# A change to a kernel

A Trainium2 kernel in raw Bass. Each change is traced through the code before it is run; then its result is given, and at the end why.

## The inputs

The reference program's inputs, by name, type and shape:

~~~text
x: float32 [2, 1024, 256]
ctx_1024: float32 [2, 77, 256]
mask_BxS2_bk0: bool [2, 77]
g_xattn: float32 [1]
g_ffn: float32 [1]
L0_xattn_W: float32 [256, 256]
L0_xattn_b: float32 [256]
L0_ffn_w_router: float32 [256, 8]
L0_ffn_fc1_w: float32 [8, 256, 512]
L0_ffn_fc2_w: float32 [8, 256, 256]
L0_ffn_gate_w: float32 [256, 512]
L0_ffn_up_w: float32 [256, 512]
L0_ffn_down_w: float32 [512, 256]
~~~

## The kernel

This version passes the check below. Parts that the changes do not touch are left out, as marked.

~~~python
import concourse.bass as bass
from concourse import mybir
from contextlib import ExitStack
F32 = mybir.dt.float32
F32R = mybir.dt.float32r
BF16 = mybir.dt.bfloat16
I32 = mybir.dt.int32
U8 = mybir.dt.uint8
ALU = mybir.AluOpType
ACT = mybir.ActivationFunctionType
X = mybir.AxisListType.X
P = 128
B, S, D = 2, 1024, 256
J = 77
E, I = 8, 256
F = 512
TOK = B * S
NT = TOK // P
TB = S // P
NG = 8
GT = NT // NG
GN = GT * P
K = D // P
# ... lines 24 to 26 left out
ST = SN // P
UNITS = NS * FC
REGION = TOK + P
PAD_ROW = E * REGION
ROW = D + 4
N_TILES = (2 * TOK + E * (P - 1)) // P
NOWHERE = 1.0e6
BIG = 1.0e30
EPS = 1e-5
SCH = 6
WCH = 3 * E
CHUNKS = SCH + WCH
# ... lines 39 to 46 stand in the diff
    parts = nc.dram_tensor("parts", [2 * TOK, D], F32).ap()
    x_v = x.rearrange("b (p t) d -> b p t d", t=TB)
    out_v = out.rearrange("b (p t) d -> b p t d", t=TB)
    parts_v = parts.rearrange("(k b p t) d -> k b p t d", k=2, b=B, t=TB)
    with ExitStack() as ctx:
        here = [16640]
        def at_byte(name, shape, dt, byte):
            return nc.alloc_sbuf_tensor_at(name, shape, dt, offset=byte)
        def sb(name, shape, dt=F32):
            n = 1
            for d in shape[1:]:
                n *= d
            n *= 2 if dt is BF16 else 1 if dt is U8 else 4
            h = at_byte(name, shape, dt, here[0])
            here[0] += (n + 31) // 32 * 32
            return h
        def sem(name):
            return ctx.enter_context(nc.semaphore(name))
# ... lines 65 to 73 left out
        hrows = sb("hrows", [P, NT, ROW])
# ... lines 75 to 86 left out
        xp = [at_byte(f"xp{i}", [P, K, GN], F32, a1 + 8192 + 2048 * i) for i in range(2)]
        wt = at_byte("wt", [P, K, D], F32, a1 + 12288)
        y_sb_ = at_byte("y_ctx", [J, B, D], F32, a1 + 14336)
        yT = at_byte("yT", [P, K, B * J], F32, a1 + 16384)
        yp = at_byte("yp", [P, K, B * J], F32, a1 + 17664)
        a2 = a1 + 18944
        s_in = [at_byte(f"s_in{i}", [P, GT, J], F32, a2 + 640 * i) for i in range(2)]
        eT = [at_byte(f"eT{i}", [J, GN], F32, a2 + 1280 + 1024 * i) for i in range(2)]
# ... lines 95 to 106 stand in the diff
        m_xt_lo = at_byte("m_xt_lo", [P, 2, D], F32R, ht_hi_at + 2048)
        y_out = at_byte("y_out", [P, SLOTS, D], F32, ht_hi_at + 4096)
        low_buf = at_byte("low_buf", [P, NT, D], F32, sw_at)
        high_buf = at_byte("high_buf", [P, NT, D], F32, ht_lo_at)
        ident = sb("ident", [P, P])
        ones = sb("ones", [P, P], BF16)
        before = sb("before", [P, P], BF16)
# ... lines 114 to 118 left out
        tgh = sb("tgh", [P, 2])
# ... lines 120 to 133 left out
        s_inv = sb("s_inv", [P, NT])
        s_coef = sb("s_coef", [P, NT])
        pick = sb("pick", [P, NT, E], BF16)
        mx = sb("mx", [P, 2, NT])
        idx = sb("idx", [P, 2, NT])
# ... lines 139 to 146 stand in the diff
        e9 = sb("e9", [P, E + 1])
        down3 = sb("down3", [P, SLOTS])
        cnt = sb("cnt", [P, E])
        cnti = sb("cnti", [P, 3, E], I32)
        cum = sb("cum", [P, 5, E])
# ... lines 152 to 163 left out
        assert here[0] <= 229376, here[0]
        bank = [ctx.enter_context(nc.psum_tensor(f"bank{i}", [P, 512], F32)) for i in range(8)]
        GU = ((bank[0], bank[1]), (bank[2], bank[3]))
        BD = (bank[4], bank[7])
        BP = (bank[1], bank[7])
# ... lines 169 to 175 stand in the diff
        s = {n: sem(n) for n in names}
        x_in = [sem(f"x_in{g}") for g in range(NG)]
        small_in, wt_in, yT_in, y_in, mask_in = (sem(n) for n in ("small_in", "wt_in", "yT_in", "y_in", "mask_in"))
        chunk_in = [sem(f"chunk_in{i}") for i in range(CHUNKS // 2)]
        tile_in = [sem(f"tile_in{i}") for i in range(SLOTS)]
# ... lines 181 to 183 left out
        def after(eng, name, value):
            if not (isinstance(value, int) and value <= 0):
                eng.wait_ge(s[name], value)
# ... lines 187 to 189 left out
        def bc_mid(ap, n):
            return ap.unsqueeze(1).broadcast_to([ap.shape[0], n, ap.shape[1]])
        def bc_last(ap, n):
            return ap.unsqueeze(2).broadcast_to([ap.shape[0], ap.shape[1], n])
        def at(t3, i):
            return t3[:, bass.ds(i, 1), :].rearrange("p a d -> p (a d)")
        def batch_of(g):
            return g // (NG // B)
        def chunk_bufs(i):
            c = ORDER[i]
            raw_, hi_, lo_ = (sw_raw, sw_hi, sw_lo) if c < SCH else (ew_raw, ew_hi, ew_lo)
# ... lines 201 to 209 stand in the diff
            eng.tensor_tensor(out=lo_, in0=raw_, in1=hi_.bitcast(F32), op=ALU.subtract)\
                .then_inc(s["chunk_lp" if by_pool(i) else "chunk_lv"], 1)
        block = ctx.enter_context(nc.Block())
        @block.sync
        def _(sp):
            def load_x(g):
                b, t = g // (NG // B), GT * (g % (NG // B))
# ... lines 217 to 224 stand in the diff
                c = ORDER[i]
                to = sw_raw[:, c:c + 2, :] if c < SCH else ew_raw[:, c - SCH:c - SCH + 2, :]
                sp.dma_start(to, chunks[c:c + 2].rearrange("c p n -> p c n")).then_inc(chunk_in[i // 2], 16)
            after(sp, "const_r", 6)
            sp.dma_start(rows[PAD_ROW:PAD_ROW + P, :], pad_rows[:]).then_inc(s["pads"], 16)
            after(sp, "tb", 2)
            for e in range(E):
                c = sp.value_load(cnti[0:1, 0, e:e + 1], min_val=0, max_val=TOK)
                sp.dma_start(rows[bass.ds(c + e * REGION, P), :], pad_rows[:]).then_inc(s["pads"], 16)
            after(sp, "pads", 16 * (E + 1))
            after(sp, "scattered", 16 * 2 * NT)
            after(sp, "tiles_known", 3)
            def load_tile(t, p):
# ... lines 238 to 240 left out
                sp.dma_start(hrows[:, p, :], rows[bass.ds(off, P), :]).then_inc(tile_in[p], 16)
# ... lines 242 to 249 left out
            for part, landed, buf in ((0, low_in, low_buf), (1, high_in, high_buf)):
# ... lines 251 to 253 left out
                for p in range(SLOTS):
                    sp.wait_ge(part_out[p], n[p])
# ... lines 256 to 263 left out
        def _(pool):
# ... lines 265 to 278 left out
            def rstd_first(g0, g1):
                pool.wait_ge(s["mean1"], g1)
                rstd("1", slice(GT * g0, GT * g1), ve1, mv1, nm1, rs1).then_inc(s["rstd1"], g1 - g0)
            def norm_first(g):
                after(pool, "rstd1", g + 1)
                after(pool, "xt_ps", g - 1)
                for j in range(GT):
                    i = GT * g + j
                    pool.tensor_scalar(xn[g % 2][:, j, :], acc[:, i, :], nm1[:, i:i + 1], rs1[:, i:i + 1],
                                       ALU.add, ALU.mult).then_inc(s["xn_ready"], 1)
            def rstd_second(g):
                pool.wait_ge(s["mean2"], g + 1)
                sl = slice(GT * g, GT * g + GT)
                rstd("2", sl, ve2, mv2, nm2, rs2).then_inc(s["pow2"], 1)
                pool.wait_ge(s["pow2"], g + 1)
                pool.tensor_tensor(out=nb2[:, sl], in0=nm2[:, sl], in1=rs2[:, sl], op=ALU.mult).then_inc(s["rstd2"], 1)
# ... lines 295 to 297 left out
            pool.memset(ones[:], 1.0).then_inc(s["const_c"], 1)
# ... lines 299 to 304 left out
                                                 (down3, -1, SLOTS, SLOTS - 1, 0)):
                pool.iota(t_[:], pattern=[[step_, n_]], base=base_, channel_multiplier=by_row,
                          allow_small_or_imprecise_dtypes=True).then_inc(s["const_c"], 1)
            pool.iota(hrows[:, :, D].rearrange("p (b t) -> p b t", b=B), pattern=[[S, B], [1, TB]], base=0,
                      channel_multiplier=TB, allow_small_or_imprecise_dtypes=True).then_inc(s["const_r"], 1)
# ... lines 310 to 317 stand in the diff
                    norm_first(t + 1)
# ... lines 319 to 339 stand in the diff
                pool.indirect_dma_start(
                    out=parts, out_offset=bass.IndirectOffsetOnAxis(ap=dst[p][:, 0:1], axis=0),
                    in_=y_out[:, p, :], in_offset=None, bounds_check=2 * TOK - 1, oob_is_err=False,
                ).then_inc(part_out[p], 16)
# ... lines 344 to 349 left out
        def _(a):
# ... lines 351 to 355 left out
            def cut_hi(i):
                a.wait_ge(chunk_in[i // 2], 16)
                if i == IN_A:
                    after(a, "mt_ps", NG)
                if i == CHUNKS - 4:
                    after(a, "tiles_known", 3)
                hi(chunk_bufs(i)[1], chunk_bufs(i)[0], "chunk_h")
            a.wait_ge(small_in, 16)
            a.activation(tg[:], sm[:, 0:2], ACT.Tanh).then_inc(s["tanh_g"], 1)
            hi(wr[:, :, 0:E], wr_raw, "wr_h")
            def context_relu():
                after(a, "yp_ps", 1)
                for o in range(K):
                    a.activation(yp[:, o, :], bank[7][:, o * B * J:(o + 1) * B * J], ACT.Relu, bias=bcol[:, o:o + 1])\
                        .then_inc(s["yp_r"], 1)
            def copy_xt(g):
                after(a, "xt_ps", g + 1)
                after(a, "xp_ps", K * (g - 1))
                hi(xt[g % 2][:], bank[0][:], "xt")
            def project_relu(g):
                after(a, "sc_ps", g - 1)
                for o in range(K):
                    after(a, "xp_ps", K * g + o + 1)
                    a.activation(xp[g % 2][:, o, :], BP[o][:, 0:GN], ACT.Relu, bias=bcol[:, o:o + 1])\
                        .then_inc(s["xp"], 1)
            def softmax_exp(g):
                after(a, "sc_max", g + 1)
                for j in range(GT):
                    i = GT * g + j
                    a.activation(s_in[g % 2][:, j, :], s_in[g % 2][:, j, :], ACT.Exp, bias=s_max[:, i:i + 1],
                                 accum_out=s_sum[:, i:i + 1]).then_inc(s["sc_exp"], 1)
            def copy_eT(g):
                after(a, "eT_ps", g + 1)
                after(a, "mt_ps", g - 1)
                hi(eT[g % 2][:], bank[3][0:J, 0:GN], "eT")
            def norm_second(g):
                after(a, "rstd2", g + 1)
                for j in range(GT):
                    i = GT * g + j
                    a.activation(hrows[:, i, 0:D], acc[:, i, :], ACT.Identity, bias=nb2[:, i:i + 1],
                                 scale=rs2[:, i:i + 1]).then_inc(s["h_ready"], 1)
            def turn_h(g):
                after(a, "hT_ps", g + 1)
                hi(ht_hi[:, :, g * GN:(g + 1) * GN], bank[5][:].rearrange("p (k n) -> p k n", k=K), "ht_h")
            def silu(n):
                after(a, "gate_ps", n + 1)
                after(a, "act_l", n - 1)
                a.activation(act[:, n % 2, :], GU[n % 2][0][:], ACT.Silu).then_inc(s["sil"], 1)
            def silu_hi(n):
# ... lines 405 to 449 stand in the diff
                hi(m_xt_hi[:, p, :], M_X[p][:, 0:D], "xT_h")
            def m_silu(t, p):
                after(a, "h1_ps", t + 1)
                after(a, "aT_ps", t - 1)
# ... lines 454 to 496 left out
        def _(v):
            TT, TS, STT = v.tensor_tensor, v.tensor_scalar, v.scalar_tensor_tensor
            def lo(out_, in_, hi_, name):
                return TT(out_, in_, hi_.bitcast(F32), ALU.subtract).then_inc(s[name], 1)
            def stats_first(g):
# ... lines 502 to 505 left out
                for j in range(GT):
                    ins = v.bn_aggr(mv1[:, GT * g + j, :], st1[:, GT * g + j, :])
                ins.then_inc(s["mean1"], 1)
            def softmax_in(g):
                after(v, "sc_ps", g + 1)
                after(v, "eT_ps", g - 1)
                TT(s_in[g % 2][:], bank[2][:, 0:GT * J].rearrange("p (t j) -> p t j", t=GT),
                   bc_mid(mbias[:, batch_of(g), :], GT), ALU.add).then_inc(s["sc_in"], 1)
                after(v, "sc_in", g + 1)
                v.tensor_reduce(s_max[:, GT * g:GT * g + GT], s_in[g % 2][:], X, ALU.max, negate=True)\
                    .then_inc(s["sc_max"], 1)
            def softmax_out(g):
                sl = slice(GT * g, GT * g + GT)
                after(v, "sc_exp", GT * (g + 1))
                v.reciprocal(s_inv[:, sl], s_sum[:, sl]).then_inc(s["s_inv"], 1)
                after(v, "s_inv", g + 1)
                TS(s_coef[:, sl], s_inv[:, sl], tg[:, 0:1], None, ALU.mult).then_inc(s["coef"], 1)
            def residual(g):
                after(v, "mt_ps", g + 1)
                after(v, "coef", g + 1)
                for j in range(GT):
                    i = GT * g + j
                    STT(out=acc[:, i, :], in0=bank[4][:, j * D:j * D + D], scalar=s_coef[:, i:i + 1], in1=acc[:, i, :],
                        op0=ALU.mult, op1=ALU.add).then_inc(s["resid"], 1)
            def stats_second(g):
                for j in range(GT):
                    after(v, "resid", GT * g + j + 1)
                    v.bn_stats(st2[:, GT * g + j, :], acc[:, GT * g + j, :]).then_inc(s["stats2"], 1)
                after(v, "stats2", GT * g + GT)
                for j in range(GT):
                    ins = v.bn_aggr(mv2[:, GT * g + j, :], st2[:, GT * g + j, :])
                ins.then_inc(s["mean2"], 1)
            def turn_h(g):
                after(v, "ht_h", g + 1)
                sl = slice(g * GN, (g + 1) * GN)
                lo(ht_lo[:, :, sl], bank[5][:].rearrange("p (k n) -> p k n", k=K), ht_hi[:, :, sl], "ht_l")
            def product(n):
                after(v, "sil", n + 1)
                after(v, "up_ps", n + 1)
                TT(act[:, n % 2, :], act[:, n % 2, :], GU[n % 2][1][:], ALU.mult).then_inc(s["prod"], 1)
            def product_lo(n):
                after(v, "act_h", n + 1)
                after(v, "dn_ps", n - 1)
                lo(act_lo[:, n % 2, :], act[:, n % 2, :], act_hi[:, n % 2, :], "act_l")
            def add_down(g):
                after(v, "dn_ps", FC * g + FC)
                for j in range(ST):
                    i = ST * g + j
                    STT(out=acc[:, i, :], in0=BD[j // 2][:, (j % 2) * D:(j % 2) * D + D], scalar=tg[:, 1:2],
                        in1=acc[:, i, :], op0=ALU.mult, op1=ALU.add).then_inc(s["dn_added"], 1)
            stats_first(0)
            stats_first(1)
            v.wait_ge(mask_in, 16)
            TS(mbias[:], mrow[:], -BIG, None, ALU.mult).then_inc(s["mask_b"], 1)
            after(v, "wr_h", 1)
            lo(wr[:, :, E:2 * E], wr_raw, wr[:, :, 0:E], "wr_l")
# ... lines 562 to 646 stand in the diff
            then(TS(cnti[:, 1, :], cnt[:], float(P - 1), None, ALU.add), "tb")
            then(TS(cnti[:, 2, :], cnti[:, 1, :], 7, None, ALU.arith_shift_right), "tb")
            then(v.tensor_copy(cum[:, 0, :], cnti[:, 2, :]), "tb")
            product(6)
            for i, d in enumerate((1, 2, 4)):
                v.tensor_copy(cum[:, i + 1, 0:d], cum[:, i, 0:d]).then_inc(s["tb"], 1)
                n["tb"] += 1
                then(TT(cum[:, i + 1, d:E], cum[:, i, d:E], cum[:, i, 0:E - d], ALU.add), "tb")
            for k in range(2):
                TS(turns_f[:, k, :], down3[:], cum[:, 3, E - 2 + k:E - 1 + k], None, ALU.add).then_inc(s["tb"], 1)
            n["tb"] += 2
            product_lo(6)
            v.wait_ge(s["tb"], n["tb"])
            then(v.tensor_copy(turns_i[:], turns_f[:]), "tb")
            TS(turns_n[:], turns_i[:], 2, 4, ALU.arith_shift_right, ALU.logical_shift_left).then_inc(s["tiles_known"], 1)
            then(TT(cmp9[:, :, 0:E], bc_mid(cum[:, 3, :], N_TILES), bc_last(tix[:], E), ALU.is_le), "tb")
            then(v.tensor_reduce(t_exp[:], cmp9[:, :, 0:E], X, ALU.add), "tb")
            TS(t_w[:], t_exp[:], float(E - 1), None, ALU.min).then_inc(s["tiles_known"], 1)
# ... lines 665 to 667 left out
            v.memset(cmp9b[:, :, E], float(PAD_ROW)).then_inc(s["tb"], 1)
            n["tb"] += 1
            then(STT(out=cmp9b[:, :, 0:E], in0=bc_last(tix[:], E), scalar=float(P), in1=bc_mid(cum[:, 2, :], N_TILES),
                     op0=ALU.mult, op1=ALU.add), "tb")
            product_lo(7)
            then(TT(cmp9[:], bc_mid(e9[:], N_TILES), bc_last(t_exp[:], E + 1), ALU.is_equal), "tb")
# ... lines 674 to 686 stand in the diff
            def m_dst(t, i, turns):
                v.wait_ge(tile_in[i], 16 * turns)
                TS(dst_tmp[:, bass.ds(t, 1)], hrows[:, i, D + 1:D + 2], t_exp[:, bass.ds(t, 1)], float(TOK),
                   ALU.not_equal, ALU.mult).then_inc(s["dst_t"], 1)
                after(v, "dst_t", t + 1)
                TT(dstf[:, bass.ds(t, 1)], dst_tmp[:, bass.ds(t, 1)], hrows[:, i, D:D + 1], ALU.add)\
                    .then_inc(s["dst_f"], 1)
                STT(out=w_t[:, bass.ds(t, 1)], in0=dst_tmp[:, bass.ds(t, 1)], scalar=hrows[:, i, D + 3:D + 4],
                    in1=hrows[:, i, D + 2:D + 3], op0=ALU.mult, op1=ALU.add).then_inc(s["w_f"], 1)
            def m_index(t, i, turns):
# ... lines 697 to 699 left out
                v.tensor_copy(dst[i][:], dstf[:, bass.ds(t, 1)]).then_inc(s["dst_i"], 1)
            def m_prod(t, p):
                after(v, "m_sil", t + 1)
                TT(act[:, p, 0:I], act[:, p, 0:I], M_H[p][:, I:2 * I], ALU.mult).then_inc(s["m_prod"], 1)
# ... lines 704 to 739 left out
            for g in range(NS):
                sl = slice(ST * g, ST * g + ST)
                v.wait_ge(low_in[g], 16)
                TT(acc[:, sl, :], acc[:, sl, :], low_buf[:, sl, :], ALU.add).then_inc(s["low_added"], 1)
            for g in range(NS):
                sl = slice(ST * g, ST * g + ST)
# ... lines 746 to 749 left out
        def _(pe):
            both = lambda h, l, *ix: (h[ix], l[ix])
            full_ = slice(None)
            def mm3(ps, lhs, rhs, n, first=True, last=True, lone=True):
                i, total, ins = 0, 3 * n, None
                for k in range(n):
                    (lh, ll), (rh, rl) = lhs(k), rhs(k)
                    for a, b in ((lh, rh), (lh, rl), (ll, rh)):
                        ins = pe.matmul(ps, a, b, start=first and i == 0, stop=last and i == total - 1,
                                        skip_group_check=not lone)
# ... lines 760 to 763 left out
            for o in range(K):
                for k in range(K):
                    ins = pe.matmul(bank[7][:, o * B * J:(o + 1) * B * J], wt[:, k, o * P:o * P + P], yT[:, k, :],
# ... lines 767 to 769 left out
            def turn_x(g):
                after(pe, "xn_ready", GT * (g + 1))
                after(pe, "xt", g)
                for k in range(K):
                    for j in range(GT):
                        ins = pe.transpose(bank[0][:, k * GN + j * P:k * GN + j * P + P],
                                           xn[g % 2][:, j, k * P:(k + 1) * P], ident[:])
                ins.then_inc(s["xt_ps"], 1)
            def project(g):
                after(pe, "xt", g + 1)
                after(pe, "xp", K * g)
                for o in range(K):
                    for k in range(K):
                        ins = pe.matmul(BP[o][:, 0:GN], wt[:, k, o * P:o * P + P], xt[g % 2][:, k, :],
                                        start=k == 0, stop=k == K - 1)
                    ins.then_inc(s["xp_ps"], 1)
            def scores(g):
                after(pe, "xp", K * (g + 1))
                after(pe, "sc_in", g)
                b = batch_of(g)
                for j in range(GT):
                    for k in range(K):
                        ins = pe.matmul(bank[2][:, j * J:(j + 1) * J], xp[g % 2][:, k, j * P:j * P + P],
                                        yp[:, k, b * J:(b + 1) * J], start=k == 0, stop=k == K - 1)
                ins.then_inc(s["sc_ps"], 1)
            def turn_e(g):
                after(pe, "sc_exp", GT * (g + 1))
                after(pe, "eT", g)
                for j in range(GT):
                    ins = pe.transpose(bank[3][0:J, j * P:(j + 1) * P], s_in[g % 2][:, j, :], ident[:])
                ins.then_inc(s["eT_ps"], 1)
            def matched(g):
                after(pe, "eT", g + 1)
                after(pe, "resid", GT * g)
                b = batch_of(g)
                for j in range(GT):
                    ins = pe.matmul(bank[4][:, j * D:j * D + D], eT[g % 2][:, j * P:j * P + P], y_sb_[:, b, :],
                                    start=True, stop=True)
                ins.then_inc(s["mt_ps"], 1)
            def turn_h(g):
                after(pe, "h_ready", GT * (g + 1))
                after(pe, "ht_l", g)
                for k in range(K):
                    for j in range(GT):
                        ins = pe.transpose(bank[5][:, k * GN + j * P:k * GN + j * P + P],
                                           hrows[:, GT * g + j, k * P:(k + 1) * P], ident[:])
                ins.then_inc(s["hT_ps"], 1)
            def router(g):
                after(pe, "ht_l", g + 1)
                for j in range(GT):
                    i = GT * g + j
                    at_ = i * 2 * E
                    for k in range(K):
                        pe.matmul(bank[6][:, at_:at_ + 2 * E], ht_hi[:, k, i * P:(i + 1) * P], wr[:, k, :],
                                  start=k == 0, stop=False, skip_group_check=True)
# ... lines 825 to 853 stand in the diff
                for j in range(ST):
                    ins = mm3(BD[j // 2][:, (j % 2) * D:(j % 2) * D + D],
                              lambda k: both(act_hi, act_lo, full_, n % 2, slice(j * P, j * P + P)),
# ... lines 857 to 898 stand in the diff
                for k in range(K):
                    ins = pe.transpose(M_X[p][:, k * P:(k + 1) * P], hrows[:, i, k * P:(k + 1) * P], ident[:])
                ins.then_inc(s["xT_ps"], 1)
            def expert_of(t):
                return nc.values_load(t_w[0:1, bass.ds(t, 1)], engines=(mybir.EngineType.PE,), min_val=0,
# ... lines 904 to 911 left out
            def m_turn_a(t, p):
                after(pe, "m_prod", t + 1)
                after(pe, "aT_l", t - 1)
                for k in range(K):
                    ins = pe.transpose(M_A[p][:, k * P:(k + 1) * P], act[:, p, k * P:(k + 1) * P], ident[:])
                ins.then_inc(s["aT_ps"], 1)
            def m_down(t, p, e):
                after(pe, "aT_l", t + 1)
                after(pe, "y_sb", t - 1)
                mm3(M_Y[p][:, 0:D], lambda k: both(act_hi, act_lo, full_, p, slice(k * P, k * P + P)),
                    lambda k: weights(e, 2, k * D, k * D + D), K).then_inc(s["y2_ps"], 1)
# ... lines 923 to 930 left out
            after(pe, "tiles_known", 3)
# ... lines 932 to 957 left out
            t0 = SLOTS * turns_ + 4
# ... lines 959 to 962 left out
def kernel(**inputs):
# ... lines 964 to 975 left out
    down = lambda a: a.reshape(-1, 2, P, D).transpose(0, 2, 1, 3).reshape(-1, P, 512)
# ... lines 977 to 994 left out
~~~

## The check

Each version is built for the chip and then run in the instruction-level simulator with its race detector on. The run must end, and the outputs must be finite and agree with the reference within bounds. A version can fail by a data race, a semaphore race, a deadlock, NaN or inf, wrong values, a read of memory that it has not written, or a refusal by the build. The simulator fills memory that was never written with NaN and refuses most reads of bytes that still belong to an earlier tile. The race detector takes semaphore waits and drains, with what follows from them, as order. Queue order serves between TensorE's matmuls and transposes, except in the row-tile case below; on another engine it does not order a compute instruction's write after an earlier compute instruction's read, whatever the distance. It also counts as data races, when nothing orders them, two engines on one PSUM bank and 32-partition quadrant, reads included; two matmuls from different row tiles of one tiling mode into one bank and quadrant; and two Pool instructions in which different Q7 cores both read or both write the same 16 partitions, the cores being counted from each operand's start partition. A wait on an engine's compute instruction covers its earlier compute instructions. Most reads of SBUF or PSUM bytes last written under another tensor's name are refused, padding included.

## Change 1, to the kernel above

~~~diff
--- before.py
+++ after.py
@@ -39,8 +39,10 @@
 SLOTS = 4
 UNROLL = 6
 SMALL = 2 + K + K * E
-IN_A = 14
-BY_POOL = 22
+NH = 2
+HT = NT // NH
+IN_A = 8
+BY_POOL = 21
 ORDER = list(range(SCH + 8)) + list(range(SCH + 12, CHUNKS)) + list(range(SCH + 8, SCH + 12))
 def build(nc, x, ctx_t, ctx_in, mask, small, W_t, chunks, out):
     rows = nc.dram_tensor("rows", [PAD_ROW + P, ROW], F32).ap()
@@ -95,12 +97,12 @@
         mbias = at_byte("mbias", [P, B, J], F32, a2 + 3328)
         mrow = at_byte("mrow", [P, B, J], U8, a2 + 3968)
         a3 = ew_hi_at + 8 * 2048
-        lgl = at_byte("lgl", [P, NT, E], F32, a3)
-        lg = at_byte("lg", [P, NT, E], F32, a3 + 512)
-        qa = at_byte("qa", [P, NT, E], F32, a3 + 1024)
-        oh = at_byte("oh", [P, 2, NT, E], F32, a3 + 1536)
-        place = at_byte("place", [P, NT, E], F32, a3 + 2560)
-        q = at_byte("q", [P, 2, NT, E], F32, a3 + 3072)
+        lgx = at_byte("lgx", [P, HT, 2 * E], F32, a3)
+        lg = at_byte("lg", [P, HT, E], F32, a3 + 512)
+        qa = at_byte("qa", [P, HT, E], F32, a3 + 768)
+        oh = at_byte("oh", [P, 2, HT, E], F32, a3 + 1024)
+        place = at_byte("place", [P, HT, E], F32, a3 + 1536)
+        q = at_byte("q", [P, 2, HT, E], F32, a3 + 1792)
         cmp9 = at_byte("cmp9", [P, N_TILES, E + 1], F32, a3 + 4096)
         cmp9b = at_byte("cmp9b", [P, N_TILES, E + 1], F32, a3 + 4096 + 1408)
         m_xt_hi = at_byte("m_xt_hi", [P, 2, D], F32R, ht_hi_at)
@@ -139,8 +141,8 @@
         i_low = sb("i_low", [P, NT])
         low_first = sb("low_first", [P, NT])
         wsm = sb("wsm", [P, 4, NT])
-        slotf = sb("slotf", [P, 2, NT])
-        slot = sb("slot", [P, 2, NT], I32)
+        slotf = sb("slotf", [P, 2, HT])
+        slot = sb("slot", [P, NH, 2, HT], I32)
         e_m8 = sb("e_m8", [P, E])
         e_reg = sb("e_reg", [P, E])
         tix = sb("tix", [P, N_TILES])
@@ -169,7 +171,7 @@
         M_H, M_Y, M_A, M_X = (bank[0], bank[1]), (bank[4], bank[7]), (bank[2], bank[3]), (bank[5], bank[6])
         names = """const_i const_c const_r const_m stats1 mean1 pre1 rstd1 xn_ready yp_ps yp_r tanh_g tg_half mask_b wr_h wr_l
             xt_ps xt xp_ps xp sc_ps sc_in sc_max sc_exp eT_ps eT mt_ps s_inv coef resid stats2 mean2 pre2 pow2 rstd2 h_ready
-            hT_ps ht_h ht_l lg_ps rt picked rank_ps wts w_tanh fields slots scattered pads tb tiles_known
+            hT_ps ht_h ht_l lg_ps lg_read rt picked rank_ps placed wts w_sign w_tanh fields slots scattered pads tb tiles_known
             chunk_h chunk_lp chunk_lv gate_ps up_ps sil prod act_h act_l dn_ps dn_added
             xT_ps xT_h xT_l h1_ps m_sil m_prod aT_ps aT_h aT_l y2_ps y_sb dst_t dst_f w_f dst_i passed
             low_added done outs""".split()
@@ -201,9 +203,9 @@
             c = c if c < SCH else c - SCH
             return raw_[:, c, :], hi_[:, c, :], lo_[:, c, :]
         def by_pool(i):
-            return i % 2 == 0 if i < IN_A else i < BY_POOL
+            return i < IN_A or i >= BY_POOL
         def chunks_at(slot_):
-            return 1 if 1 <= slot_ <= NG else 2 if NG < slot_ else 0
+            return 1 if 1 <= slot_ <= NG else 0
         def cut_lo(eng, i):
             after(eng, "chunk_h", i + 1)
             raw_, hi_, lo_ = chunk_bufs(i)
@@ -217,8 +219,9 @@
                 sp.dma_start(acc[:, GT * g:GT * g + GT, :], x_v[b, :, t:t + GT, :]).then_inc(x_in[g], 16)
             load_x(0)
             sp.dma_start(sm[:], small).then_inc(small_in, 16)
+            sp.dma_start(mrow[:], mask).then_inc(mask_in, 16)
             load_x(1)
-            sp.dma_start(mrow[:], mask).then_inc(mask_in, 16)
+            sp.wait_ge(x_in[0], 16)
             for g in range(2, NG):
                 load_x(g)
             for i in range(0, CHUNKS, 2):
@@ -310,8 +313,44 @@
             pool.memset(pad_rows[:, 0:D], 0.0).then_inc(s["const_r"], 1)
             pool.memset(pad_rows[:, D:D + 1], NOWHERE).then_inc(s["const_r"], 1)
             pool.memset(pad_rows[:, D + 1:ROW], 0.0).then_inc(s["const_r"], 3)
+            def weigh(h):
+                sl = slice(HT * h, HT * h + HT)
+                after(pool, "picked", h + 1)
+                pool.tensor_tensor(out=low_first[:, sl], in0=idx[:, 0, sl], in1=idx[:, 1, sl], op=ALU.subtract)\
+                    .then_inc(s["wts"], 1)
+                pool.tensor_tensor(out=wsm[:, 1, sl], in0=mx[:, 0, sl], in1=mx[:, 1, sl], op=ALU.subtract)\
+                    .then_inc(s["wts"], 1)
+                pool.wait_ge(s["wts"], 6 * h + 2)
+                pool.tensor_scalar(i_low[:, sl], low_first[:, sl], 0.0, float(E), ALU.min, ALU.add).then_inc(s["wts"], 1)
+                pool.tensor_scalar(wsm[:, 0, sl], low_first[:, sl], 0.0, 2.0, ALU.is_lt, ALU.mult).then_inc(s["wts"], 1)
+                pool.wait_ge(s["wts"], 6 * h + 4)
+                pool.tensor_tensor(out=hrows[:, sl, D + 1], in0=i_low[:, sl], in1=idx[:, 1, sl], op=ALU.add)\
+                    .then_inc(s["fields"], 1)
+                pool.tensor_scalar(wsm[:, 0, sl], wsm[:, 0, sl], -1.0, None, ALU.add).then_inc(s["wts"], 1)
+                pool.wait_ge(s["wts"], 6 * h + 5)
+                pool.tensor_tensor(out=wsm[:, 2, sl], in0=wsm[:, 0, sl], in1=wsm[:, 1, sl], op=ALU.mult)\
+                    .then_inc(s["wts"], 1)
+            def weight_fields(h):
+                sl = slice(HT * h, HT * h + HT)
+                after(pool, "tg_half", 2)
+                after(pool, "w_tanh", h + 1)
+                pool.tensor_scalar(hrows[:, sl, D + 2], wsm[:, 3, sl], tgh[:, 0:1], tgh[:, 0:1], ALU.mult, ALU.add)\
+                    .then_inc(s["fields"], 1)
+                pool.tensor_scalar(hrows[:, sl, D + 3], wsm[:, 3, sl], tgh[:, 1:2], None, ALU.mult)\
+                    .then_inc(s["fields"], 1)
+            def scatter(h):
+                after(pool, "h_ready", HT * (h + 1))
+                after(pool, "fields", 3 * (h + 1))
+                after(pool, "const_r", 6)
+                after(pool, "slots", h + 1)
+                for n in range(2 * HT):
+                    k, i = n % 2, n // 2
+                    pool.indirect_dma_start(
+                        out=rows, out_offset=bass.IndirectOffsetOnAxis(ap=slot[:, h, k, i:i + 1], axis=0),
+                        in_=hrows[:, HT * h + i, :], in_offset=None, bounds_check=PAD_ROW - 1, oob_is_err=False,
+                    ).then_inc(s["scattered"], 16)
             done = 0
-            for t in range(NG + 4):
+            for t in range(NG + 2):
                 if t in (1, 2, 3):
                     rstd_first(2 * t, 2 * t + 2)
                 if 2 <= t + 1 < NG:
@@ -319,21 +358,16 @@
                 if 0 <= t - 2 < NG:
                     rstd_second(t - 2)
                 for i in range(done, done + chunks_at(t)):
-                    if by_pool(i):
-                        cut_lo(pool, i)
+                    cut_lo(pool, i)
                 done += chunks_at(t)
-            for i in range(IN_A, BY_POOL):
+            weigh(0)
+            weight_fields(0)
+            scatter(0)
+            weigh(1)
+            weight_fields(1)
+            scatter(1)
+            for i in range(BY_POOL, CHUNKS):
                 cut_lo(pool, i)
-            after(pool, "h_ready", 2 * NG)
-            after(pool, "fields", 3)
-            after(pool, "const_r", 6)
-            after(pool, "slots", 1)
-            for n in range(2 * NT):
-                k, i = n % 2, n // 2
-                pool.indirect_dma_start(
-                    out=rows, out_offset=bass.IndirectOffsetOnAxis(ap=slot[:, k, i:i + 1], axis=0),
-                    in_=hrows[:, i, :], in_offset=None, bounds_check=PAD_ROW - 1, oob_is_err=False,
-                ).then_inc(s["scattered"], 16)
             def scatter_part(t, p):
                 after(pool, "y_sb", t + 1)
                 apart(pool, "dst_i", t + 1)
@@ -405,45 +439,52 @@
                 after(a, "prod", n + 1)
                 after(a, "dn_ps", n - 1)
                 hi(act_hi[:, n % 2, :], act[:, n % 2, :], "act_h")
+            def weight_tanh(h):
+                sl = slice(HT * h, HT * h + HT)
+                after(a, "wts", 6 * (h + 1))
+                a.activation(wsm[:, 3, sl], wsm[:, 2, sl], ACT.Tanh, scale=0.5).then_inc(s["w_tanh"], 1)
             done = 0
-            for t in range(NG + 4):
-                if t < NG:
-                    copy_xt(t)
+            for t in range(NG):
+                copy_xt(t)
                 if t == 0:
                     context_relu()
-                if 0 <= t - 3 < NG:
+                if 0 <= t - 3:
                     norm_second(t - 3)
-                if 0 <= t - 1 < NG:
+                if 0 <= t - 1:
                     softmax_exp(t - 1)
-                if t == NG:
-                    silu(0)
-                if t == NG + 1:
-                    silu(1)
-                    silu_hi(0)
-                if t == NG + 2:
-                    silu(2)
-                    silu_hi(1)
-                if t == NG + 3:
-                    silu_hi(2)
-                if t < NG:
-                    project_relu(t)
-                if 0 <= t - 1 < NG:
+                project_relu(t)
+                if 0 <= t - 1:
                     copy_eT(t - 1)
-                if 0 <= t - 3 < NG:
+                if 0 <= t - 3:
                     turn_h(t - 3)
                 for i in range(done, done + chunks_at(t)):
                     cut_hi(i)
                 done += chunks_at(t)
+            norm_second(NG - 3)
+            turn_h(NG - 3)
+            softmax_exp(NG - 1)
+            silu(0)
+            copy_eT(NG - 1)
+            cut_hi(IN_A - 1)
+            norm_second(NG - 2)
+            turn_h(NG - 2)
+            silu(1)
+            silu_hi(0)
+            norm_second(NG - 1)
+            weight_tanh(0)
+            silu(2)
+            silu_hi(1)
+            turn_h(NG - 1)
+            silu_hi(2)
             i = IN_A
             for n in range(3, UNITS):
                 silu(n)
-                if n == 5:
-                    after(a, "wts", 3)
-                    a.activation(wsm[:, 3, :], wsm[:, 2, :], ACT.Tanh, scale=0.5).then_inc(s["w_tanh"], 1)
-                for i in range(i, min(CHUNKS, i + (3 if i < BY_POOL else 1))):
+                for i in range(i, min(i + 2, CHUNKS)):
                     cut_hi(i)
                 i = min(i + 1, CHUNKS)
                 silu_hi(n)
+                if n == 6:
+                    weight_tanh(1)
             def m_x(t, p):
                 after(a, "xT_ps", t + 1)
                 after(a, "h1_ps", t - 1)
@@ -562,85 +603,87 @@
             after(v, "tanh_g", 1)
             TS(tgh[:, 0:1], tg[:, 1:2], 0.5, None, ALU.mult).then_inc(s["tg_half"], 1)
             TS(tgh[:, 1:2], tg[:, 1:2], -1.0 / TOK, None, ALU.mult).then_inc(s["tg_half"], 1)
-            done = 0
-            for t in range(NG + 4):
-                if 0 <= t - 2 < NG:
+            n = {"rt": 0, "tb": 0}
+            def then(ins, name="rt"):
+                ins.then_inc(s[name], 1)
+                n[name] += 1
+                v.wait_ge(s[name], n[name])
+            def read_logits(h):
+                after(v, "lg_ps", (NG // NH) * (h + 1))
+                lp = bank[6][:, HT * h * 2 * E:HT * (h + 1) * 2 * E].rearrange("p (t e) -> p t e", e=2 * E)
+                v.tensor_copy(lgx[:], lp).then_inc(s["lg_read"], 1)
+            def top(h, k):
+                sl = slice(HT * h, HT * h + HT)
+                then(v.tensor_reduce(mx[:, k, sl], lg[:], X, ALU.max))
+                then(TT(qa[:], lg[:], bc_last(mx[:, k, sl], E), ALU.is_equal))
+                then(TT(qa[:], qa[:], bc_mid(e_m8[:], HT), ALU.mult))
+                then(v.tensor_reduce(idx[:, k, sl], qa[:], X, ALU.min))
+                then(TT(oh[:, k], bc_mid(e_m8[:], HT), bc_last(idx[:, k, sl], E), ALU.is_equal))
+            def first_choice(h):
+                after(v, "lg_read", h + 1)
+                then(TT(lg[:], lgx[:, :, 0:E], lgx[:, :, E:2 * E], ALU.add))
+                top(h, 0)
+            def second_choice(h):
+                sl = slice(HT * h, HT * h + HT)
+                then(STT(out=lg[:], in0=oh[:, 0], scalar=-BIG, in1=lg[:], op0=ALU.mult, op1=ALU.add))
+                top(h, 1)
+                TT(pick[:, sl, :], oh[:, 0], oh[:, 1], ALU.add).then_inc(s["picked"], 1)
+            def slots(h, ps):
+                after(v, "rank_ps", h + 1)
+                rk = ps[:, 0:HT * E].rearrange("p (t e) -> p t e", e=E)
+                TT(place[:], rk, bc_mid(e_reg[:], HT), ALU.add).then_inc(s["placed"], 1)
+                after(v, "placed", h + 1)
+                then(TT(q[:].rearrange("p k t e -> p k (t e)"), oh[:].rearrange("p k t e -> p k (t e)"),
+                        bc_mid(place[:].rearrange("p t e -> p (t e)"), 2), ALU.mult))
+                then(v.tensor_reduce(slotf[:], q[:], X, ALU.add))
+                v.tensor_copy(slot[:, h], slotf[:]).then_inc(s["slots"], 1)
+            for t in range(NG):
+                if 0 <= t - 2:
                     residual(t - 2)
                     stats_second(t - 2)
-                if 0 <= t - 1 < NG:
+                if 0 <= t - 1:
                     if t == 1:
                         after(v, "mask_b", 1)
                     softmax_in(t - 1)
                 if t in (0, 1, 2):
                     stats_first(2 * t + 2)
                     stats_first(2 * t + 3)
-                if t == NG + 1:
-                    product(0)
-                if t == NG + 2:
-                    product(1)
-                    product_lo(1)
-                    product(2)
-                if 0 <= t - 1 < NG:
+                if 0 <= t - 1:
                     softmax_out(t - 1)
-                if 0 <= t - 3 < NG:
+                if 0 <= t - 3:
                     turn_h(t - 3)
-                if t == NG + 1:
-                    product_lo(0)
-                if t == NG + 3:
-                    product_lo(2)
-                for i in range(done, done + chunks_at(t)):
-                    if not by_pool(i):
-                        cut_lo(v, i)
-                done += chunks_at(t)
-            n = {"rt": 0, "wts": 0, "tb": 0}
-            def then(ins, name="rt"):
-                ins.then_inc(s[name], 1)
-                n[name] += 1
-                v.wait_ge(s[name], n[name])
             after(v, "const_c", 7)
-            after(v, "lg_ps", NG)
-            lp = bank[6][:, 0:NT * 2 * E].rearrange("p (t e) -> p t e", e=2 * E)
-            then(v.tensor_copy(lgl[:], lp[:, :, E:2 * E]))
-            then(TT(lg[:], lp[:, :, 0:E], lgl[:], ALU.add))
-            def top(k):
-                then(v.tensor_reduce(mx[:, k, :], lg[:], X, ALU.max))
-                then(TT(qa[:], lg[:], bc_last(mx[:, k, :], E), ALU.is_equal))
-                then(TT(qa[:], qa[:], bc_mid(e_m8[:], NT), ALU.mult))
-                then(v.tensor_reduce(idx[:, k, :], qa[:], X, ALU.min))
-                then(TT(oh[:, k], bc_mid(e_m8[:], NT), bc_last(idx[:, k, :], E), ALU.is_equal))
-            top(0)
+            read_logits(0)
+            residual(NG - 2)
+            stats_second(NG - 2)
+            softmax_in(NG - 1)
+            turn_h(NG - 3)
+            first_choice(0)
+            second_choice(0)
+            softmax_out(NG - 1)
+            residual(NG - 1)
+            stats_second(NG - 1)
+            turn_h(NG - 2)
+            product(0)
+            product_lo(0)
+            slots(0, bank[7])
+            product(1)
+            product_lo(1)
+            turn_h(NG - 1)
+            product(2)
+            product_lo(2)
+            read_logits(1)
+            first_choice(1)
             product(3)
-            then(STT(out=lg[:], in0=oh[:, 0], scalar=-BIG, in1=lg[:], op0=ALU.mult, op1=ALU.add))
-            top(1)
-            TT(pick[:], oh[:, 0], oh[:, 1], ALU.add).then_inc(s["picked"], 1)
+            second_choice(1)
             product_lo(3)
-            TT(low_first[:], idx[:, 0, :], idx[:, 1, :], ALU.is_lt).then_inc(s["wts"], 1)
-            TT(wsm[:, 1, :], mx[:, 0, :], mx[:, 1, :], ALU.subtract).then_inc(s["wts"], 1)
-            TT(i_low[:], idx[:, 0, :], idx[:, 1, :], ALU.min).then_inc(s["rt"], 1)
-            n["rt"] += 1
             product(4)
-            v.wait_ge(s["wts"], 2)
-            TS(wsm[:, 0, :], low_first[:], 2.0, -1.0, ALU.mult, ALU.add).then_inc(s["rt"], 1)
-            n["rt"] += 1
-            v.wait_ge(s["rt"], n["rt"])
-            TT(wsm[:, 2, :], wsm[:, 0, :], wsm[:, 1, :], ALU.mult).then_inc(s["wts"], 1)
-            TS(hrows[:, :, D + 1], i_low[:], float(E), None, ALU.add).then_inc(s["fields"], 1)
             product_lo(4)
-            after(v, "rank_ps", 1)
-            rk = bank[5][:, 0:NT * E].rearrange("p (t e) -> p t e", e=E)
-            then(TT(place[:], rk, bc_mid(e_reg[:], NT), ALU.add))
-            v.tensor_copy(cnt[:], bank[5][:, NT * E:(NT + 1) * E]).then_inc(s["tb"], 1)
-            then(TT(q[:].rearrange("p k t e -> p k (t e)"), oh[:].rearrange("p k t e -> p k (t e)"),
-                    bc_mid(place[:].rearrange("p t e -> p (t e)"), 2), ALU.mult))
-            then(v.tensor_reduce(slotf[:], q[:], X, ALU.add))
-            v.tensor_copy(slot[:], slotf[:]).then_inc(s["slots"], 1)
-            after(v, "tg_half", 2)
+            add_down(0)
+            slots(1, bank[5])
+            v.tensor_copy(cnt[:], bank[5][:, HT * E:(HT + 1) * E]).then_inc(s["tb"], 1)
             product(5)
-            after(v, "w_tanh", 1)
-            TS(hrows[:, :, D + 2], wsm[:, 3, :], tgh[:, 0:1], tgh[:, 0:1], ALU.mult, ALU.add).then_inc(s["fields"], 1)
-            TS(hrows[:, :, D + 3], wsm[:, 3, :], tgh[:, 1:2], None, ALU.mult).then_inc(s["fields"], 1)
             product_lo(5)
-            add_down(0)
             n["tb"] = 1
             v.wait_ge(s["tb"], 1)
             then(v.tensor_copy(cnti[:, 0, :], cnt[:]), "tb")
@@ -674,13 +717,15 @@
             then(TT(cmp9b[:], cmp9b[:], cmp9[:], ALU.mult), "tb")
             then(v.tensor_reduce(t_offf[:], cmp9b[:], X, ALU.add), "tb")
             v.tensor_copy(t_off[:], t_offf[:]).then_inc(s["tiles_known"], 1)
+            i = IN_A
             for u in range(8, UNITS):
                 product(u)
                 product_lo(u)
                 if u % FC == 1:
                     add_down(u // FC - 1)
-                if BY_POOL + u - 8 < CHUNKS:
-                    cut_lo(v, BY_POOL + u - 8)
+                for i in range(i, min(i + 2, BY_POOL)):
+                    cut_lo(v, i)
+                i = min(i + 1, BY_POOL)
             def m_x(t, p):
                 after(v, "xT_h", t + 1)
                 lo(m_xt_lo[:, p, :], M_X[p][:, 0:D], m_xt_hi[:, p, :], "xT_l")
@@ -825,29 +870,30 @@
                         ins = pe.matmul(bank[6][:, at_:at_ + E], ht_lo[:, k, i * P:(i + 1) * P], wr[:, k, 0:E],
                                         start=False, stop=k == K - 1, skip_group_check=True)
                 ins.then_inc(s["lg_ps"], 1)
-            def rank():
-                after(pe, "picked", 1)
-                ps = bank[5]
-                pe.matmul(ps[:, 0:NT * E], before[:], pick[:].rearrange("p t e -> p (t e)"), start=True, stop=False,
-                          skip_group_check=True)
-                for j in range(NT):
-                    n = NT - j
-                    ins = pe.matmul(ps[:, (j + 1) * E:(NT + 1) * E].rearrange("p (t e) -> p t e", e=E), ones[:],
-                                    bc_mid(pick[:, j, :], n), start=False, stop=j == NT - 1, skip_group_check=True)
+            def rank(h, ps):
+                after(pe, "picked", h + 1)
+                last = h == NH - 1
+                here_ = HT * h
+                pe.matmul(ps[:, 0:HT * E], before[:], pick[:, here_:here_ + HT, :].rearrange("p t e -> p (t e)"),
+                          start=True, stop=False, skip_group_check=True)
+                for j in range(here_ + HT if last else HT - 1):
+                    t0 = max(0, j + 1 - here_)
+                    t1 = HT + 1 if last else HT
+                    ins = pe.matmul(ps[:, t0 * E:t1 * E].rearrange("p (t e) -> p t e", e=E), ones[:],
+                                    bc_mid(pick[:, j, :], t1 - t0), start=False, stop=t1 == t0 + 1,
+                                    skip_group_check=True)
                 ins.then_inc(s["rank_ps"], 1)
             def gate_up(n):
                 g, f = n // FC, n % FC
                 after(pe, "ht_l", (SN // GN) * (g + 1))
-                after(pe, "chunk_lp", 2)
-                after(pe, "chunk_lv", 2)
+                after(pe, "chunk_lp", 4)
                 after(pe, "prod", n - 1)
                 for ps, c, name in ((GU[n % 2][0], 0, "gate_ps"), (GU[n % 2][1], 2, "up_ps")):
                     mm3(ps[:], lambda k: both(sw_hi, sw_lo, full_, c + k, slice(f * P, f * P + P)),
                         lambda k: both(ht_hi, ht_lo, full_, k, slice(g * SN, (g + 1) * SN)), K).then_inc(s[name], 1)
             def down(n):
                 g, f = n // FC, n % FC
-                after(pe, "chunk_lp", SCH // 2)
-                after(pe, "chunk_lv", SCH // 2)
+                after(pe, "chunk_lp", SCH)
                 after(pe, "act_l", n + 1)
                 if f == 0:
                     after(pe, "dn_added", ST * g)
@@ -857,42 +903,51 @@
                               lambda k: both(sw_hi, sw_lo, full_, 4 + f // 2, slice((f % 2) * D, (f % 2) * D + D)),
                               1, first=f == 0 and j % 2 == 0, last=f == FC - 1, lone=False)
                 ins.then_inc(s["dn_ps"], 1)
-            for t in range(NG + 4):
-                if t < NG:
-                    turn_x(t)
+            for t in range(NG):
+                turn_x(t)
                 if t == 1:
                     pe.wait_ge(y_in, 16)
                 if t == 4:
                     after(pe, "wr_l", 1)
-                if 0 <= t - 1 < NG:
+                if 0 <= t - 1:
                     scores(t - 1)
                 if 0 <= t - 4:
                     router(t - 4)
-                if t < NG:
-                    if t == 0:
-                        after(pe, "yp_r", K)
-                    project(t)
-                if t == NG:
-                    after(pe, "xp", K * NG)
-                if t == NG + 1:
-                    after(pe, "eT", NG)
-                if NG <= t < NG + 3:
-                    gate_up(t - NG)
-                if 0 <= t - 1 < NG:
+                if t == 0:
+                    after(pe, "yp_r", K)
+                project(t)
+                if 0 <= t - 1:
                     turn_e(t - 1)
-                if 0 <= t - 3 < NG:
+                if 0 <= t - 3:
                     turn_h(t - 3)
-                if 0 <= t - 1 < NG:
+                if 0 <= t - 1:
                     matched(t - 1)
-                if t == NG + 2:
-                    after(pe, "resid", NT)
-                    down(0)
+            scores(NG - 1)
+            turn_h(NG - 3)
+            after(pe, "xp", K * NG)
+            gate_up(0)
+            after(pe, "lg_read", 1)
+            router(NG - 4)
+            turn_e(NG - 1)
+            router(NG - 3)
+            matched(NG - 1)
+            turn_h(NG - 2)
+            after(pe, "eT", NG)
+            gate_up(1)
             after(pe, "const_c", 2)
+            rank(0, bank[7])
+            router(NG - 2)
+            gate_up(2)
+            turn_h(NG - 1)
+            after(pe, "resid", NT)
+            after(pe, "placed", 1)
+            down(0)
+            router(NG - 1)
             for n in range(3, UNITS):
                 gate_up(n)
                 down(n - 2)
-                if n == 4:
-                    rank()
+                if n == 5:
+                    rank(1, bank[5])
             def m_turn_x(t, p, i, turns):
                 pe.wait_ge(tile_in[i], 16 * turns)
                 after(pe, "xT_l", t - 1)
~~~

### Trace

1. Hunks in order.
   - Constants: `NH`=2, `HT`=8, `IN_A` 14→8, `BY_POOL` 22→21.
   - Scratch at `a3`: `lgl` goes, `lgx` comes, and the rest is halved.
   - `slotf` is halved; `slot` becomes [P,2,2,8].
   - Semaphores `lg_read`, `placed`, `w_sign` are added; `by_pool` and `chunks_at` change.
   - SP: the mask load moves up and a wait on `x_in[0]` is added.
   - Pool: `weigh`, `weight_fields`, `scatter` per half, and new chunk cuts.
   - ScalarE: the tail is unrolled, with `weight_tanh(h)`.
   - VectorE: routing is done in halves, with `slots(h, ps)`.
   - TensorE: `rank(h, ps)` on bank 7 then bank 5, an unrolled tail, and waits on `chunk_lp` only.

2. Scratch bytes. `lgx` is 8·16·4 = 512 at `a3`; `lg` 256 at 512; `qa` 256 at 768; `oh` 512 at 1024; `place` 256 at 1536; `q` 512 at 1792, ending at 2304. `cmp9` starts at 4096. Nothing overlaps inside the block. The block lies on ew_hi chunks 8 to 11, which `ORDER` cuts last, and `if i == CHUNKS - 4: after(a, "tiles_known", 3)` guards them. The exact value of `a1` is left out.

3. Chunk counts. `chunks_at` gives one at slots 1 to 8. ScalarE's loop runs t=0..7 and cuts 0..6, then `cut_hi(IN_A - 1)` cuts 7. Pool's loop runs t=0..9 and cuts 0..7. ScalarE from n=3: 8,9; then 10,11; n=12 cuts 26,27 and n=13 cuts 28,29. Afterwards the range is empty. VectorE from u=8: 8,9; …; u=13: 18,19; u=14: only 20, because of `min(i + 2, BY_POOL)`. Pool ends with 21..29. Each chunk is cut once, and `by_pool` names the same engine, so each semaphore has one producer: 17 on `chunk_lp`, 13 on `chunk_lv`. `gate_up` needs chunks 0..3 and waits for 4; `down` waits for 6. Later waits on the totals are left out. Does the earlier `IN_A` expose live phase-A buffers? `if i == IN_A: after(a, "mt_ps", NG)` now comes at chunk 8, earlier than before, so it is stricter.

4. Tail tile indices. After the loop `turn_h` and `norm_second` have done 0..4, `softmax_*`, `scores`, `matched` 0..6, `residual` 0..5 and `router` 0..3. The tail adds 5,6,7; 7; 6,7; and 4..7. None is lost.

5. Can the tails deadlock? `read_logits(0)` needs `lg_ps` 4: router(3) ran at t=7 and needs `ht_l` 4, reached at VectorE's t=6. `residual(6)` needs `mt_ps` 7, from t=7. TensorE's `scores(7)` needs `xp` 16, from ScalarE's loop. `turn_h(5)` needs `h_ready` 12 from `norm_second(5)`, with `rstd2` 6 from Pool's t=7. `gate_up(0)` needs `chunk_lp` 4. `router(4)` needs `lg_read` 1. `turn_e(7)` needs `softmax_exp(7)`, ahead of `silu(0)` on ScalarE. `matched(7)` needs `resid` 14, before the routing work on VectorE. `turn_h(6)` needs `h_ready` 14: Pool's `rstd_second(6)` precedes `cut_lo(7)`. All can be met.

6. Continuing. `rank(0)` needs `picked` 1, which VectorE sets before `softmax_out(7)`. VectorE's `product_lo(0)` needs `silu_hi(0)`, which comes after `silu(1)` and hence `gate_up(1)`, ahead of `rank(0)`. `slots(0)` then gives `placed` 1. ScalarE's `weight_tanh(0)` needs `wts` 6 from Pool, which needs `picked` 1 and `chunk_h` 8; both are earlier. `gate_up(2)` needs `prod` 1. `turn_h(7)` needs `h_ready` 16, ahead of `weight_tanh(0)`. `down(0)` needs `resid` 16, `placed` 1 and `act_l` 1. `silu_hi(2)` waits for `dn_ps` 1 and follows. `router(7)` needs `ht_l` 8, met before `product(2)`. No cycle.

7. Middle and last trips. `rank(1)` follows `down(3)` at n=5 and needs `picked` 2; VectorE reaches it after `product(3)`. `add_down(0)` needs `dn_ps` 4, set before `rank(1)`. `slots(1)` follows. `down(4)` needs `dn_added` 4, already given. `weight_tanh(1)` after `silu_hi(6)` needs `wts` 12; Pool's `weigh(1)` follows `scatter(0)`, whose `slots` 1, `fields` 3 and `h_ready` 8 are met. `product(6)` sits in the table block, so `silu_hi(6)` is served. `cut_hi(26)` at n=12 waits for `tiles_known` 3, issued before VectorE's u=8. This closes.

8. PSUM conflicts. Bank 6: VectorE's first read is fenced by `after(pe, "lg_read", 1)`, the second by `lg_ps` 8. Router starts clear only bits, as the Trainium skill's PSUM page says, and finished columns keep their data. Bank 7: ScalarE's last projection read is covered by `xp` 16 before `rank(0)`, and VectorE's `place` read by `after(pe, "placed", 1)` before `down(0)`. Bank 5: `rank(1)` follows `ht_l` 8. Banks 0, 1: `xp` 16. Bank 2: `sc_exp` 16 implies `sc_in` 8. Bank 3: `eT` 8. Each has an ordering wait.

9. `rank` values. h=0: 64 columns; j=0..6 add to columns 8(j+1)..63. h=1: the start matmul writes 0..63; j=0..7 add to 0..71; j=8 to 8..71; j=15 to 64..71. The start clears the whole bank's bits, so 64..71 is first overwritten and then accumulates. That equals totals over 16 tiles, as `cnt` expects. Correct.

10. Reused scratch on VectorE. `oh[:, 0]` is rewritten by `first_choice(1)` after `pick` read it without a local wait. `after(v, "rank_ps", 1)` follows TensorE's wait on `picked` 1, so it is ordered. `slotf` is rewritten in `slots(1)` while `tensor_copy(slot[:, 0])` read it with no VectorE wait on `slots`. Is that a write after an unordered read? `product(1)` is later than the copy, ScalarE's `silu_hi(1)` waits on its `prod` 2, and `product_lo(1)` waits on `act_h` 2. That covers the copy. `lgx`, `lg`, `qa`, `place` and `q` end in `then` or `placed` waits.

11. Pool arithmetic. `idx0−idx1`, min 0, +8, +`idx1` equals min(idx0, idx1)+8. The comparison times 2, minus 1, is the old sign. The `wts` thresholds 6h+2, 6h+4, 6h+5 match two, two, one increments, and the sixth is the product. The in-place `wsm` update follows its wait. `fields` rises by 3 per half. All operands are SBUF, starting at partition 0, so the Q7 split is equal and the PSUM ban on GpSimd is respected. `tgh` is fenced by `tg_half` 2.

12. Scatter. Each half issues 16 DMAs, 32·16 = 512 in all, which is `16 * 2 * NT`. Rows in half 1 still being written are disjoint from the rows half 0 sends. `const_r` 6 covers the token column. `w_sign` is unused and harmless.

13. Forecast. No printed fault stands. The riskiest new access is `rank(0)` and `slots(0)` borrowing bank 7, closed by `xp` 16 in front and `after(pe, "placed", 1)` behind. What remains open are the unprinted waits on chunk totals. A pass is expected.

Verdict before the run: it passes the check (chance of passing: 77 in 100).

### Result

The version passed the check. It also gave the right result on a Trainium2 chip.

## Why change 1 passed

A near version deadlocked:

~~~text
DeadlockException: Deadlock detected!
simulate(): machine quiescent with 42 timeline(s) still parked — deadlock:
  core 0 I-1123: parked on SemWait { wait: SyncWait { sync_type: semaphore, id: 157, ant_name: Some("gate_ps"), wait_mode: sem_ge_imm, wait_value: Some(1), wait_reg: None }, receive_overhead_ns: 8 }
  core 0 I-1768: parked on SemWait { wait: SyncWait { sync_type: semaphore, id: 126, ant_name: Some("mt_ps"), wait_mode: sem_ge_imm, wait_value: Some(8), wait_reg: None }, receive_overhead_ns: 11 }
[cut]
~~~

From that version to this one:

~~~diff
--- before.py
+++ after.py
@@ -887,6 +887,5 @@
                 g, f = n // FC, n % FC
                 after(pe, "ht_l", (SN // GN) * (g + 1))
-                after(pe, "chunk_lp", 2)
-                after(pe, "chunk_lv", 2)
+                after(pe, "chunk_lp", 4)
                 after(pe, "prod", n - 1)
                 for ps, c, name in ((GU[n % 2][0], 0, "gate_ps"), (GU[n % 2][1], 2, "up_ps")):
@@ -895,6 +894,5 @@
             def down(n):
                 g, f = n // FC, n % FC
-                after(pe, "chunk_lp", SCH // 2)
-                after(pe, "chunk_lv", SCH // 2)
+                after(pe, "chunk_lp", SCH)
                 after(pe, "act_l", n + 1)
                 if f == 0:
~~~

The easiest place to break was `gate_up`. `return i < IN_A or i >= BY_POOL` gives chunks 0 to 7 to Pool, so the first increments of `chunk_lv` come from VectorE's `cut_lo(v, i)`, which stands after `product(u)` in the loop from u=8. TensorE's early units therefore may wait only on Pool's count. `after(pe, "chunk_lp", 4)` and, in `down`, `after(pe, "chunk_lp", SCH)` do that; Pool reaches 7 in its own loop without needing any gate product; only its eighth cut does, since `cut_hi(IN_A - 1)` stands after `silu(0)` on ScalarE, and neither wait asks for 8.

The near version kept `after(pe, "chunk_lv", 2)`. `gate_up(0)` then waits for a cut that VectorE makes only after `product(8)`, which itself needs `gate_up(8)`. The message fits: a wait on `gate_ps` for 1 is that of `silu(0)`, and a wait on `mt_ps` for 8 is that of `residual(7)`, whose `matched(7)` is queued behind `gate_up(0)`. TensorE's own entry is in the cut part, so its wait is read from the code. The `chunk_lv` wait in `down` (for 3) would block in the same way; not run alone.

The rule comes from the code: a wait must not need an increment that lies behind output that the waiter's engine gives only after that wait.

The trace in hindsight. The forecast was right. Step 3 decided it: it assigned chunks 0 to 7 to Pool, set the waits of 4 and 6 against that, and counted 17 and 13 cuts, which recount correctly. Step 5 then found `chunk_lp` 4 satisfiable. Step 13 names bank 7 as the riskiest access; the near version's fault was in the chunk waits instead, already covered by steps 3 and 5. The later chunk totals were left out; the pass settles that doubt for the run made. Step 2's unseen `a1` and step 3's unprinted totals were the rests on missing lines that the trace named; the values of `NS` and `FC`, which the unit numbers in step 3 use, are not printed either.

To carry over. When work is moved between engines that count on separate semaphores, recount at every consumer which engine now gives the first increments, and check that the new producer does not sit behind output that the consumer gives only after its wait.
